# A change to a kernel

A Trainium2 kernel in Tile for eight cores. Each change is traced through the code before it is run; then its result is given, and at the end why.

## The inputs

From the reference program:

~~~python
kernel_name = 'mk_xattn_ffn_d1_seqx_r4_db638b'
~~~

The reference program's inputs, by name, type and shape, before any split over the cores:

~~~text
x: bfloat16 [16, 256, 256]
ctx_1024: bfloat16 [16, 256, 256]
L0_xattn_igate_kernel: bfloat16 [768, 8]
L0_xattn_igate_bias: bfloat16 [8]
L0_xattn_fgate_kernel: bfloat16 [768, 8]
L0_xattn_fgate_bias: bfloat16 [8]
L0_xattn_outnorm_weight: bfloat16 [8, 32]
L0_ffn_w12: bfloat16 [8, 1024, 256]
L0_ffn_w3: bfloat16 [8, 256, 512]
L0_ffn_gate_w: bfloat16 [8, 256]
~~~

## The kernel

This version passes the check below. Parts that the changes do not touch are left out, as marked.

~~~python
import math
from contextlib import ExitStack
import concourse.bass as bass
import concourse.tile as tile
from concourse import mybir
from concourse.libnrt import PhysicalAddress, get_dma_mask_from_physical, logical_to_physical_core_id
BF = mybir.dt.bfloat16
F32 = mybir.dt.float32
U32 = mybir.dt.uint32
I32 = mybir.dt.int32
ALU = mybir.AluOpType
ACT = mybir.ActivationFunctionType
AX = mybir.AxisListType
ENG = mybir.EngineType
GROUPS = [list(range(8))]
MESH = ("core_a", "core_b", "hbm")
C = 64
def input_shard_spec():
    return {
        "x": (MESH, None, None),
        "ctx_1024": (MESH, None, None),
        "L0_ffn_w12": (MESH, None, None),
        "L0_ffn_w3": (MESH, None, None),
    }
WEIGHT = {
# ... lines 26 to 259 left out
class Plan:
    LAT = {"P": 0.2, "A": 0.13, "D": 0.13, "G": 0.15}
    def __init__(self, banks, free):
        self.banks = {k: [0.0] * n for k, n in banks.items()}
        self.free = dict(free)
        self.ops, self.tiles, self.hints, self.boost = {}, {}, [], {}
    def op(self, name, eng, fn, deps=(), acq=(), uses=(), at=0.0, tail=0.0, every=False):
        assert name not in self.ops, name
        for tag, tile in acq:
            self.tiles[tile] = dict(tag=tag, users=set())
            uses = (*uses, tile)
        self.ops[name] = dict(eng=eng, fn=fn, deps=list(deps), acq=acq, uses=uses, at=at, tail=tail, every=every)
# ... lines 272 to 283 left out
        def path(n):
            if n not in memo:
                memo[n] = ops[n]["tail"] + min(ops[n]["eng"].values()) + 0.13 + max((path(m) for m in succ[n]), default=0.0)
            return memo[n]
# ... lines 288 to 307 left out
                    last = [end_ + 0.15 for u in o["uses"] for e_, end_ in self.tiles[u].get("last", {}).items() if e_ != e]
# ... lines 309 to 319 left out
            for tag, tile in o["acq"]:
# ... lines 321 to 323 left out
                self.tiles[tile]["slot"] = k
# ... lines 325 to 340 left out
def kernel(tc, ins, outs):
    nc = tc.nc
    V, S, G, T = nc.vector, nc.scalar, nc.gpsimd, nc.tensor
# ... lines 344 to 346 left out
    HL = 0.5 * math.log(32.0)
# ... lines 348 to 355 left out
    ):
        x_sb = cp.tile([128, 4, 256], BF, name="x_sb")
        c_sb = cp.tile([128, 4, 256], BF, name="c_sb")
        wraw = cp.tile([128, 2, 6, 8], BF, name="wraw")
        w12_sb = cp.tile([128, 8, 256], BF, name="w12_sb")
        w3_sb = cp.tile([128, 2, 512], BF, name="w3_sb")
        braw = cp.tile([48, 1], BF, name="braw")
        ow_sb = cp.tile([128, 256], BF, name="ow_sb")
        gw_sb = cp.tile([8, 256], BF, name="gw_sb")
# ... lines 365 to 384 left out
        dif = cp.tile([128, 128], F32, name="dif")
        iotaC = cp.tile([128, C], BF, name="iotaC")
        iota8 = cp.tile([128, 2, 8], F32, name="iota8")
        d16 = cp.tile([128, 16], F32, name="d16")
        ident = cp.tile([128, 128], BF, name="ident")
        identf = cp.tile([128, 128], F32, name="identf")
        neg = cp.tile([128, 4, 128], BF, name="neg")
        tri = cp.tile([128, 128], BF, name="tri")
        cen = cp.tile([128, 128], BF, name="cen")
        bm = cp.tile([128, 4], F32, name="bm")
        zero = cp.tile([128, 1], F32, name="zero")
        ones = cp.tile([128, 1], BF, name="ones")
        most = cp.tile([1, 2], I32, name="most")
        over = cp.tile([1, 1], I32, name="over")
        sel16 = cp.tile([128, 16], F32, name="sel16")
        sel = cp.tile([128, 16, 128], BF, name="sel")
        m2 = cp.tile([128, 256], BF, name="m2")
        wz = cp.tile([128, 2, 6, 48], BF, name="wz")
        bias = cp.tile([48, 1], F32, name="bias")
        v1 = cp.tile([128, 4, 8, 33], BF, name="v1")
        cTm = [cp.tile([128, 4, 2, 256], BF, name=f"cTm{b}") for b in range(2)]
        sb_ = [cp.tile([128, 2, 4, 33], BF, name=f"sb{b}") for b in range(2)]
        st6 = cp.tile([128, 4, 6], F32, name="st6")
        mv = cp.tile([128, 4, 2], F32, name="mv")
        lnv = cp.tile([128, 4], F32, name="lnv")
        rs = cp.tile([128, 4], F32, name="rs")
        q_sb = cp.tile([128, 4, 256], BF, name="q_sb")
        cT = [cp.tile([128, 2, 256], BF, name=f"cT{b}") for b in range(2)]
        qT = [cp.tile([128, 2, 256], BF, name=f"qT{b}") for b in range(2)]
        wT = [cp.tile([128, 1024], BF, name=f"wT{k}") for k in range(3)]
        wall = [cp.tile([128, 8, 1024], BF, name=f"wall{k}") for k in range(3)]
        af = cp.tile([16, 256], F32, name="af")
        mf = cp.tile([16, 256], F32, name="mf")
        ef = cp.tile([16, 256], F32, name="ef")
        lf = cp.tile([16, 256], F32, name="lf")
        cs = cp.tile([16, 256], F32, name="cs")
        av = cp.tile([16, 256], F32, name="av")
        mm = cp.tile([16, 256], F32, name="mm")
        rr = cp.tile([16, 4, 128], F32, name="rr")
        aT = cp.tile([128, 2, 16], F32, name="aT")
        wf = cp.tile([128, 4, 16], F32, name="wf")
        gsum = cp.tile([8, 1], F32, name="gsum")
        gwc = cp.tile([8, 256], F32, name="gwc")
        gwT = cp.tile([128, 2, 8], F32, name="gwT")
        o_sb = [cp.tile([128, 2, 256], BF, name=f"o_sb{b}") for b in range(2)]
        oall = [cp.tile([128, 8, 512], BF, name=f"oall{b}") for b in range(2)]
# ... lines 431 to 433 left out
        def send_weights(k):
            inc = cc.remote_dma_broadcast_einops(wall[k][:], wT[k][:], remote_sem=cc.sems[k], repeat="R p f -> S p R f")
            cc.wait_inc(cc.sems[k], inc, acquire=[wall[k][:]])
        def transp(ps, src, b):
            for dt in range(2):
                for st in range(2):
                    T.transpose(ps[:, dt, 128 * st : 128 * st + 128], src[:, 2 * b + st, 128 * dt : 128 * dt + 128], ident[:])
        def masked_keys(b, ks):
            for k in ks:
                G.tensor_copy(cTm[b][32 * k : 32 * k + 32, k], cT[b][32 * k : 32 * k + 32])
        wm = psM.tile([128, 512], F32, name="rt")[:, 0:128]
        def warm(n):
            for _ in range(int(n)):
                T.matmul(wm, ident[:], ident[:], start=True, stop=True, skip_group_check=True)
# ... lines 448 to 478 left out
        pc = [psA.tile([128, 2, 256], BF, name="pm") for _ in range(2)]
# ... lines 480 to 486 left out
        gp = psM.tile([48, 256], F32, name="yp")
# ... lines 488 to 492 left out
        H0 = psH.tile([128, 512], F32, name="H0")
        vp = [H0[:].rearrange("p (i c) -> p i c", i=2), psH.tile([128, 2, 256], F32, name="H1")[:]]
        pq_ = [psB.tile([128, 2, 256], BF, name="pq") for _ in range(2)]
# ... lines 496 to 500 left out
        pw = [psA.tile([128, 1024], BF, name="pm") for _ in range(2)]
# ... lines 502 to 514 left out
        V.tensor_scalar(mf[:], gp[0:16], bias[0:16], 0.0, ALU.add, ALU.min)
        S.activation(ef[:], af[:], ACT.Exp, scale=-1.0)
        S.activation(lf[:], ef[:], ACT.Ln, bias=1.0)
        V.tensor_scalar(neg[:], dif[:].unsqueeze(1).to_broadcast([128, 4, 128]), 0.0, -1e30, ALU.is_lt, ALU.mult)
        for i in range(4):
# ... lines 520 to 525 left out
        pw2 = psM.tile([128, 1024], BF, name="rt")
# ... lines 527 to 529 left out
        wm = psA.tile([128, 512], F32, name="pm")[:, 0:128]
        warm(14)
        masked_keys(0, range(4))
        send_weights(0)
        masked_keys(1, range(4))
        V.tensor_tensor_scan(cs[:], mf[:], lf[:], 0.0, ALU.add, ALU.subtract)
        V.scalar_tensor_tensor(av[:], gp[32:48], bias[32:48], cs[:], ALU.add, ALU.subtract)
        for j in range(2):
            S.copy(v1[:, 2 * j : 2 * j + 2, :, 0:32], vp[j].rearrange("p i (h d) -> p i h d", h=8))
        S.copy(wT[1][:], pw[1][:])
        S.copy(wT[2][:], pw2[:])
# ... lines 541 to 550 left out
        tps = psM.tile([128, 128], F32, name="yp")
        gps = tps[:, 96:112].rearrange("p (a e) -> p a e", a=2)
        tps = tps[:, 0:96].rearrange("p (a e) -> p a e", a=6)
        for dt in range(2):
            T.transpose(gps[:, dt], gwc[:, 128 * dt : 128 * dt + 128], identf[0:8, 0:8])
        for st in range(2):
            T.transpose(tps[:, st], av[:, 128 * st : 128 * st + 128], identf[0:16, 0:16])
        V.tensor_tensor_scan(mm[:], av[:], av[:], -3.0e38, ALU.max, ALU.max)
        V.tensor_scalar(aT[:], tps[:, 0:2], -HL, None, ALU.add)
        warm(13)
        V.tensor_copy(gwT[:], gps)
        V.tensor_copy(m2[0:16], mm[:])
        V.tensor_tensor(m2[32:48], mm[:], m2[0:16], ALU.subtract)
        x1 = cp.tile([128, 4, 256], F32, name="x1")
        xln = cp.tile([128, 4, 256], BF, name="xln")
        names = set()
        def sb(name, shape, dt=F32):
            return cp.tile(shape, dt, name=name)
        def tt(e, *args):
            {"D": V, "G": G}[e].tensor_tensor(*args)
        def copy(e, o_, i_):
            V.tensor_copy(o_, i_) if e == "D" else S.copy(o_, i_)
        plan = Plan(
# ... lines 574 to 577 left out
        ps = {}
        pools = {"pm": psA, "pq": psB, "H0": psH, "H1": psH, "rt": psM, "yp": psM}
        def opens(tag, key, shape, dt=F32):
            if tag == "H0":
                ps[key] = H0[:, 0:264].rearrange("p (h d) -> p h d", h=8) if len(shape) == 3 and shape[1] == 8 else H0[:].rearrange("p (i c) -> p i c", i=2)
                return ps[key]
            ps[key] = pools[tag].tile(shape, dt, name=tag)
            return ps[key]
        def idle(t):
            if t > 0.25 and "0.h03" not in ps and plan.banks["yp"][0] <= plan.free["P"]:
                w = psM.tile([128, 512], F32, name="yp")
                for _ in range(int(0.75 * t / 0.075)):
                    T.matmul(w[:, 0:128], ident[:], ident[:], start=True, stop=True, skip_group_check=True)
        plan.idle = idle
        ps["tps"] = tps
        M0 = mm[:, 127:128]
        plan.tiles["tps"] = dict(tag="yp", users=set(), slot=0)
        plan.banks["yp"][0] = math.inf
        def rr_(e, idle):
            V.tensor_scalar(rr[:, 0], av[:, 0:128], M0, HL, ALU.subtract, ALU.subtract)
            V.tensor_scalar(rr[:, 1], mm[:, 128:256], -1.0, M0, ALU.mult, ALU.add)
            V.scalar_tensor_tensor(rr[:, 2:4].rearrange("p a c -> p (a c)"), mm[:], -1.0, cs[:], ALU.mult, ALU.subtract)
        def rrT(e, idle):
            for st in range(4):
                T.transpose(tps[:, 2 + st], rr[:, st], identf[0:16, 0:16])
        op("rr", {"D": 0.74}, rr_)
        op("rrT", {"P": 0.15}, rrT, ["rr"], uses=["tps"])
        op("wf", {"A": 0.1}, lambda e, i: S.activation(wf[:], tps[:, 2:6], ACT.Exp), ["rrT"], uses=["tps"])
        op("wfm", {"D": 0.09}, lambda e, i: V.tensor_scalar(wf[:, 2:4], wf[:, 2:4], 4e12, None, ALU.min), ["wf"])
        def attention(b):
            q = f"{b}."
            hd = slice(8 * b, 8 * b + 8)
            v1s = sb(q + "v1s", [128, 8, 33], BF)
            hs = sb(q + "hs", [128, 8, 33], BF)
            D = [sb(f"{q}D{g}", [128, 4, 128], BF) for g in range(4)]
            Cm = [sb(f"{q}Cm{g}", [128, 4, 128], BF) for g in range(4)]
            op(
                q + "st1", {"D": 0.34, "G": 0.6},
                lambda e, i: tt(e, v1s[:], v1[:, 2 * b], wf[:, 0, hd].unsqueeze(2).to_broadcast([128, 8, 33]), ALU.mult), ["wf"],
            )
            def sp(e, idle):
                t = opens("yp", q + "sp", [128, 2, 4, 33])
                for dt in range(2):
                    T.matmul(t[:, dt], c_sb[:, 2 * b, 128 * dt : 128 * dt + 128], v1s[:, 4 * dt : 4 * dt + 4], start=True, stop=True)
            op(q + "sp", {"P": 0.14}, sp, [q + "st1"], acq=[("yp", q + "sp")])
            def sbm(e, idle):
                if e == "D":
                    V.tensor_tensor(
                        sb_[b][:], ps[q + "sp"][:], bm[:].unsqueeze(1).unsqueeze(3).to_broadcast([128, 2, 4, 33]), ALU.mult
                    )
                    return
                for k in range(4):
                    S.copy(sb_[b][32 * k : 32 * k + 32, :, k], ps[q + "sp"][32 * k : 32 * k + 32, :, k])
            op(q + "sbm", {"D": 0.34, "A": 0.44}, sbm, [q + "sp"], uses=[q + "sp"])
            def hp(e, idle):
                t = opens("yp", q + "hp", [128, 8, 33])
                for dt in range(2):
                    T.matmul(t[:, 4 * dt : 4 * dt + 4], qT[b][:, dt, 128:256], sb_[b][:, dt], start=True, stop=True)
            op(q + "hp", {"P": 0.14}, hp, [q + "sbm"], acq=[("yp", q + "hp")])
            op(
                q + "hs", {"D": 0.34},
                lambda e, i: V.tensor_tensor(
                    hs[:], ps[q + "hp"][:], wf[:, 1, hd].unsqueeze(2).to_broadcast([128, 8, 33]), ALU.mult
                ),
                [q + "hp"], uses=[q + "hp"],
            )
            for g in range(4):
                t, k = g // 2, g % 2
                sl = slice(128 * t, 128 * t + 128)
                def pm(e, idle, g=g, k=k, sl=sl):
                    p = opens("pm", f"{q}pm{g}", [128, 4, 128])
                    for j in range(4):
                        T.matmul(p[:, j], sel[:, 8 * b + 4 * k + j], m2[:, sl], start=(j == 0), stop=False, skip_group_check=True)
                    T.matmul(p[:], ident[:], neg[:], start=False, stop=True, skip_group_check=True)
                def pq(e, idle, g=g, k=k, sl=sl):
                    p = opens("pq", f"{q}pq{g}", [128, 4, 128])
                    for j in range(4):
                        T.matmul(p[:, j], cTm[b][:, j, k, sl], qT[b][:, k, sl], start=True, stop=True)
                def ex(e, idle, js, g=g, k=k, t=t):
                    for j in js:
                        bh = 8 * b + 4 * k + j
                        S.activation(D[g][:, j], ps[f"{q}pm{g}"][:, j], ACT.Exp, bias=aT[:, t, bh : bh + 1])
                def pv(e, idle, g=g, k=k, t=t):
                    if k == 0:
                        opens(f"H{t}", f"{q}H{t}", [128, 8, 33])
                    for j in range(4):
                        h = 4 * k + j
                        T.matmul(
                            ps[f"{q}H{t}"][:, h, 0:33], Cm[g][:, j], v1[:, 2 * b + t, h],
                            start=(h == 0), stop=(t == 0), skip_group_check=True,
                        )
                op(f"{q}pm{g}", {"P": 0.53}, pm, acq=[("pm", f"{q}pm{g}")])
                op(f"{q}pq{g}", {"P": 0.26}, pq, acq=[("pq", f"{q}pq{g}")])
                if b == 0:
                    op(f"{q}ex{g}", {"A": 1.0}, lambda e, i, ex=ex: ex(e, i, range(4)), [f"{q}pm{g}"], uses=[f"{q}pm{g}"])
                else:
                  op(f"{q}ey{g}", {"A": 0.5}, lambda e, i, ex=ex: ex(e, i, (0, 1)), [f"{q}pm{g}"], uses=[f"{q}pm{g}"])
                  op(f"{q}ex{g}", {"A": 0.5}, lambda e, i, ex=ex: ex(e, i, (2, 3)), [f"{q}ey{g}"], uses=[f"{q}pm{g}"])
                op(
                    f"{q}Cm{g}", {"D": 0.6}, lambda e, i, g=g: V.tensor_tensor(Cm[g][:], D[g][:], ps[f"{q}pq{g}"][:], ALU.mult),
                    [f"{q}ex{g}", f"{q}pq{g}"], uses=[f"{q}pq{g}"],
                )
                if k == 0:
                    op(f"{q}pv{g}", {"P": 0.12}, pv, [f"{q}Cm{g}"], acq=[(f"H{t}", f"{q}H{t}")])
                else:
                    op(f"{q}pv{g}", {"P": 0.12}, pv, [f"{q}Cm{g}", f"{q}pv{g - 1}"], uses=[f"{q}H{t}"])
            op(
                q + "st4", {"P": 0.14},
                lambda e, i: T.matmul(ps[q + "H1"][:, :, 0:33], ident[:], hs[:], start=False, stop=True, skip_group_check=True),
                [q + "hs", q + "pv3"], uses=[q + "H1"],
            )
            vr2, rh2 = sb(q + "vr", [128, 2, 8]), sb(q + "rh", [128, 2, 8])
            for t in range(2):
                r, i = f"{q}{t}.", 2 * b + t
                hk = f"{q}H{t}"
                n, ssq, lv = (sb(r + nm, [128, 8]) for nm in ("n", "ssq", "lv"))
                vr, rh = vr2[:, t], rh2[:, t]
                sq, hw = (sb(r + nm, [128, 8, 32]) for nm in ("sq", "hw"))
                t_ = sb(r + "t", [128, 256])
                done = q + ("st4" if t else "pv1")
                def n1(e, idle, n=n, hk=hk, t=t):
                    V.scalar_tensor_tensor(n[:], ps[hk][:, :, 32], -1.0, wf[:, 2 + t, hd], ALU.mult, ALU.max)
                op(r + "sq", {"A": 0.26}, lambda e, i, sq=sq, hk=hk: S.activation(sq[:], ps[hk][:, :, 0:32], ACT.Square), [done], uses=[hk])
                op(r + "n1", {"D": 0.08}, n1, [done, "wfm"], uses=[hk])
                op(
                    r + "hw", {"D": 0.34},
# ... lines 704 to 717 left out
                if b == 0:
                    op(r + "lv", {"A": 0.1}, lambda e, i, lv=lv, vr=vr: S.activation(lv[:], vr, ACT.Ln), [r + "vr"])
                    op(r + "rh", {"A": 0.1}, lambda e, i, lv=lv, rh=rh: S.activation(rh, lv[:], ACT.Exp, scale=-0.5), [r + "lv"])
                elif t == 1:
                    rsqrt(q + "rh", rh2, vr2, [128, 2, 8], [q + "0.vr", q + "1.vr"])
                op(
                    r + "t", {"D": 0.34} if b == 0 else {"D": 0.34, "G": 0.6},
                    lambda e, i, t_=t_, hw=hw, rh=rh: tt(
                        e, t_[:].rearrange("p (h d) -> p h d", h=8), hw[:], rh.unsqueeze(2).to_broadcast([128, 8, 32]), ALU.mult
                    ),
                    [r + "rh" if b == 0 else q + "rh", r + "hw"],
# ... lines 729 to 733 left out
        def rsqrt(name, y, v, shape, deps):
            t = sb(name + "_t", shape)
            yi = y[:].bitcast(I32)
            steps = [
                lambda e, i: V.tensor_scalar(yi, v[:].bitcast(I32), 1, None, ALU.logical_shift_right),
                lambda e, i: V.tensor_scalar(yi, yi, -1.0, float(0x5F3759DF), ALU.mult, ALU.add),
            ] + 2 * [
                lambda e, i: V.tensor_tensor(t[:], y[:], y[:], ALU.mult),
                lambda e, i: V.scalar_tensor_tensor(t[:], t[:], -0.5, v[:], ALU.mult, ALU.mult),
                lambda e, i: V.scalar_tensor_tensor(y[:], t[:], 1.5, y[:], ALU.add, ALU.mult),
            ]
            for k, fn in enumerate(steps):
                last = k == len(steps) - 1
                op(name if last else f"{name}_{k}", {"D": 0.08}, fn, deps)
                deps = [f"{name}_{k}"]
        GTAG = ("pq", "pq")
        YTAG = (("yp", "H1"), ("yp", "rt"))
        def router(b):
# ... lines 752 to 756 left out
            rs2, ve = sb(q + "rs2", [128, 2]), sb(q + "ve", [128, 2])
# ... lines 758 to 760 left out
            Gb, Gw = sb(q + "Gb", [128, 2, 8, C], BF), sb(q + "Gw", [128, 2, 8, C], BF)
            GT = sb(q + "GT", [128, 2, 4, 128], BF)
            for t in range(2):
                r, i = f"{q}{t}.", 2 * b + t
                def xps(e, idle, t=t, i=i):
                    if t == 0:
                        opens("rt", q + "rt", [128, 2, 256])
                    p = ps[q + "rt"]
                    for dt in range(2):
                        T.transpose(p[:, t, 128 * dt : 128 * dt + 128], x1[:, i, 128 * dt : 128 * dt + 128], identf[:])
                def stats(e, idle, t=t, i=i):
                    S.activation(junk[:], x1[:, i], ACT.Copy, scale=1.0 / 256.0, accum_out=mv2[:, t, 0:1])
                    S.activation(junk[:], x1[:, i], ACT.Square, scale=1.0 / 16.0, accum_out=mv2[:, t, 1:2])
# ... lines 774 to 782 left out
            def var(e, idle):
                V.tensor_tensor(ve[:], mv2[:, :, 0], mv2[:, :, 0], ALU.mult)
                V.tensor_tensor(ve[:], mv2[:, :, 1], ve[:], ALU.subtract)
                V.tensor_scalar(ve[:], ve[:], 0.0, 1e-5, ALU.max, ALU.add)
            op(q + "var", {"D": 0.36}, var, [q + "0.stats", q + "1.stats"])
            sc = lambda: ps[q + "rt"][:, 0, 0:32].rearrange("p (a e) -> p a e", a=4)
            def sps(e, idle):
                p = sc()
                for t in range(2):
                    for dt in range(2):
                        T.matmul(p[:, t], xT[:, t, dt], gwT[:, dt], start=(dt == 0), stop=(dt == 1), skip_group_check=True)
            def mxix(e, idle):
                for t in range(2):
                    V.max(mx[:, t], sc()[:, t])
                for t in range(2):
                    V.max_index(ix[:, t], mx[:, t], sc()[:, t])
            op(q + "sps", {"P": 0.93}, sps, [q + "0.xT", q + "1.xT"], uses=[q + "rt"])
            op(q + "mxix", {"D": 0.35}, mxix, [q + "sps"], uses=[q + "rt"])
            def mk1(e, idle):
                V.tensor_tensor(
                    mk[:], iota8[:].unsqueeze(2).to_broadcast([128, 2, 2, 8]),
                    ix[:, :, 0:2].unsqueeze(3).to_broadcast([128, 2, 2, 8]), ALU.is_equal,
                )
                V.tensor_tensor(msk[:], mk[:, :, 0], mk[:, :, 1], ALU.add)
# ... lines 807 to 826 left out
                def rs(e, idle):
                    S.activation(ve[:], ve[:], ACT.Ln)
                    S.activation(rs2[:], ve[:], ACT.Exp, scale=-0.5)
# ... lines 830 to 833 left out
                q + "nb", {"D": 0.08}, lambda e, i: V.scalar_tensor_tensor(nb[:], mv2[:, :, 0], -1.0, rs2[:], ALU.mult, ALU.mult),
                [q + "rs2"],
            )
            def xl(e, idle, t):
                if e == "D":
                    V.tensor_scalar(xln[:, 2 * b + t], x1[:, 2 * b + t], rs2[:, t : t + 1], nb[:, t : t + 1], ALU.mult, ALU.add)
                else:
                    S.activation(xln[:, 2 * b + t], x1[:, 2 * b + t], ACT.Identity, scale=rs2[:, t : t + 1], bias=nb[:, t : t + 1])
            for t in range(2):
                op(f"{q}{t}.xln", {"A": 0.49, "D": 0.32}, lambda e, i, t=t: xl(e, i, t), [q + "nb"])
            def dd_(e, idle):
                V.tensor_tensor(dd[:], mx[:, :, 1], mx[:, :, 0], ALU.subtract)
                V.tensor_tensor(dd[:], dd[:], rs2[:], ALU.mult)
            def pp_(e, idle):
                if b == 0:
                    V.tensor_scalar(dn[:], ee[:], 1.0, None, ALU.add)
                    V.reciprocal(pp[:, :, 0], dn[:])
                    V.tensor_tensor(pp[:, :, 1], ee[:], pp[:, :, 0], ALU.mult)
                else:
                    V.tensor_scalar(pp[:, :, 0], ee[:], -0.5, 0.5, ALU.mult, ALU.add)
                    V.tensor_scalar(pp[:, :, 1], ee[:], 0.5, 0.5, ALU.mult, ALU.add)
            def tw_(e, idle):
                V.tensor_tensor(tk[:], mk[:], pp[:].unsqueeze(3).to_broadcast([128, 2, 2, 8]), ALU.mult)
                V.tensor_tensor(tw[:], tk[:, :, 0], tk[:, :, 1], ALU.add)
# ... lines 858 to 870 left out
                def gtp(e, idle, t=t):
                    if t == 0:
                        opens(GTAG[b], q + "gtp", [128, 2, 4, 128], BF)
                    for p in range(4):
                        T.transpose(ps[q + "gtp"][:, t, p], Gw[:, t, 2 * p : 2 * p + 2].rearrange("p e c -> p (e c)"), ident[:])
# ... lines 876 to 881 left out
        def experts(b, Gb, GT, posm, tw):
            q = f"{b}."
            xg = sb(q + "xg", [128, 2, 4, 4, C], BF)
            for st in range(2):
                for dt in range(2):
                    g = f"{q}ga{st}{dt}"
                    tag = "pm" if dt == 0 else "pq"
                    def ga(e, idle, st=st, dt=dt, g=g, tag=tag):
                        p = opens(tag, g, [128, 4, 2, C])
                        T.matmul(p[:], xln[:, 2 * b + st, 128 * dt : 128 * dt + 128], Gb[:, st], start=True, stop=True)
                    def xgc(e, idle, st=st, dt=dt, g=g):
                        copy(e, xg[:, dt, :, 0:4:3] if st == 0 else xg[:, dt, :, 2:0:-1], ps[g][:])
                    op(g, {"P": 0.27}, ga, [f"{q}{st}.xln", f"{q}{st}.G"], acq=[(tag, g)])
                    op(f"{q}xg{st}{dt}", {"A": 0.48, "D": 0.6}, xgc, [g], uses=[g])
            for e_ in range(8):
                p, j = e_ // 2, e_ % 2
                def f1(e, idle, half, e_=e_, p=p, j=j):
                    tag = "pq" if half else "pm"
                    hp = opens(tag, f"{q}h{half}{e_}", [128, 4, 2 * C])
                    for ht in range(4):
                        for dt in range(2):
                            c0 = 512 * half + 128 * ht
                            T.matmul(
                                hp[:, ht], wall[dt][:, e_, c0 : c0 + 128],
                                xg[:, dt, p, 2 * j : 2 * j + 2].rearrange("p a c -> p (a c)"),
                                start=(dt == 0), stop=(dt == 1), skip_group_check=True,
                            )
                def f2(e, idle, e_=e_, p=p, j=j):
                    hid = ring("hid", f"{q}hid{e_}")
                    if j == 0:
                        opens(YTAG[b][p % 2], f"{q}yp{p}", [128, 2, 256])
                    for ht in range(4):
                        T.matmul(
                            ps[f"{q}yp{p}"][:, j], hid[:, ht], wall[2][:, e_, 256 * ht : 256 * ht + 256],
                            start=(ht == 0), stop=(ht == 3), skip_group_check=True,
                        )
# ... lines 918 to 938 left out
                else:
                    op(f"{q}y{e_}", {"P": 0.53}, f2, [f"{q}hd{e_}", f"{q}y{e_ - 1}"], uses=[f"{q}yp{p}", f"{q}hid{e_}"])
                    Y = sb(f"{q}Y{p}", [128, 2, 256], BF)
                    def sc(e, idle, p=p, Y=Y):
                        if p == 0:
                            opens(f"H{b}", q + "acc", [128, 2, 256])
                        for st in range(2):
                            T.matmul(
                                ps[q + "acc"][:, st], GT[:, st, p], Y[:, st],
                                start=(p == 0 and st == 0), stop=(p == 3), skip_group_check=True,
                            )
# ... lines 950 to 962 left out
            op(
                q + "o", {"D": 0.6},
                lambda e, i: V.tensor_tensor(o_sb[b][:], x1[:, 2 * b : 2 * b + 2], ps[q + "acc"][:], ALU.add),
                [q + "sc3", "rest"], uses=[q + "acc"],
            )
            op(q + "send", {"G": 0.3}, lambda e, i: send(b), [q + "o"], tail=8.0)
        pid = nc.sync.partition_id()
        def send(b):
            phys = lambda lg, arm: logical_to_physical_core_id(lg, arm.node_id_4, trn_type="TRN2")
            for arm in tc.SwitchCoreId([ENG.Pool], n=256):
                rank = arm.logical % 8
                first = arm.logical - rank
                dst = phys(first, arm)
                pa = PhysicalAddress.from_phys(dst)
                cc.remote_dma(
                    oall[b][:, rank], o_sb[b][:].rearrange("p i d -> p (i d)"),
                    remote_sem=cc.sems[3 + b], pid=pa.pnc, routing_id=pa.rid,
                    dma_engine_mask=get_dma_mask_from_physical(arm.pa.phys, dst),
                )
                if rank == 0:
                    inc = sum(bin(get_dma_mask_from_physical(phys(first + r, arm), dst)).count("1") for r in range(8))
                    cc.wait_inc(cc.sems[3 + b], inc, acquire=[oall[b][:]])
            ov = out[:, :, :].rearrange("(r b) (s p) d -> p r b s d", b=2, p=128)
            with tc.If(pid == 0):
                for r in range(8):
                    nc.sync.dma_start(out=ov[:, r, b], in_=oall[b][:, r].rearrange("p (i d) -> p i d", i=2))
        flat = lambda t: t[:].rearrange("p a b c -> p (a b c)")[:, 0 : 32 * C].rearrange("p (t k a c) -> p t k a c", t=2, k=8, a=2)
        F = dict(
# ... lines 991 to 993 left out
        def rest(e, idle):
            n = nc.values_load(over[0:1, 0:1], engines=[ENG.DVE, ENG.PE, ENG.Activation, ENG.Pool, ENG.SP])
            bank = lambda shape, dt=F32: psM.tile(shape, dt, name="rt")
            with tc.If(n > C):
                for b, (_, _, posm, tw) in enumerate((r0, r1)):
# ... lines 999 to 1001 left out
                    V.tensor_copy(F["tw"][:], tw[:])
                    for j in range(2):
                        V.tensor_scalar(F["pos"][:, 1, j::2], posm[:, 1, 1 - j :: 2], -float(C), None, ALU.add)
                        V.tensor_copy(F["tw"][:, 1, j::2], tw[:, 1, 1 - j :: 2])
# ... lines 1006 to 1013 left out
                    with tc.For_i(0, 8, 1) as k:
                        one = bass.ds(k, 1)
                        p = bank([128, 2, 2, C])
                        for dt in range(2):
                            for t in range(2):
                                T.matmul(
                                    p[:, dt, t], xln[:, 2 * b + t, 128 * dt : 128 * dt + 128], F["Gb"][:, t, one, t], start=True, stop=True,
                                    skip_group_check=True,
                                )
                        V.tensor_copy(F["xg"][:], p[:])
# ... lines 1024 to 1026 left out
                        V.tensor_copy(F["GT"][0 : 2 * C], p[0 : 2 * C])
# ... lines 1028 to 1048 left out
                        for t in range(2):
                            T.matmul(p[:, t], F["GT"][0 : 2 * C, t], F["y"][0 : 2 * C], start=True, stop=True, skip_group_check=True)
                        V.tensor_tensor(x1[:, 2 * b : 2 * b + 2], x1[:, 2 * b : 2 * b + 2], p[:], ALU.add)
        op("over", {"D": 0.08}, lambda e, i: V.tensor_reduce(over[:], most[:], AX.X, ALU.max), ["0.most", "1.most"])
        op(
            "rest", {"D": 0.5}, rest, ["over", "0.GT", "1.GT", "1.0.xln", "1.1.xln", "1.tw", "0.si0"],
            acq=[("rt", "rest")], every=True,
        )
        rings = {nm: [sb(f"{nm}{k}", [128, 4, 2 * C], BF) for k in range(4)] for nm in ("hid", "sl")}
        def ring(tag, tile):
            return rings[tag][plan.tiles[tile]["slot"]]
# ... lines 1060 to 1072 left out
~~~

## The check

Each version is built for the chip and then run in the instruction-level simulator with its race detector on. The run must end, and the outputs must be finite and agree with the reference within bounds. A version can fail by a data race, a semaphore race, a deadlock, NaN or inf, wrong values, a read of memory that it has not written, or a refusal by the build. The simulator fills memory that was never written with NaN and refuses most reads of bytes that still belong to an earlier tile. Tile gives a tile its slot at its first write; tiles of one tag take their slots in the order in which the code first writes them, while other ready work may be reordered; a deadlock over slots is found when the kernel is built. The race detector takes semaphore waits and drains, with what follows from them, as order. Queue order serves between TensorE's matmuls and transposes, except in the row-tile case below; on another engine it does not order a compute instruction's write after an earlier compute instruction's read, whatever the distance. It also counts as data races, when nothing orders them, two engines on one PSUM bank and 32-partition quadrant, reads included; two matmuls from different row tiles of one tiling mode into one bank and quadrant; and two Pool instructions in which different Q7 cores both read or both write the same 16 partitions, the cores being counted from each operand's start partition. A wait on an engine's compute instruction covers its earlier compute instructions. Most reads of SBUF or PSUM bytes last written under another tensor's name are refused, padding included.

## Change 1, to the kernel above

~~~diff
--- before.py
+++ after.py
@@ -421,6 +421,7 @@
         av = cp.tile([16, 256], F32, name="av")
         mm = cp.tile([16, 256], F32, name="mm")
         rr = cp.tile([16, 4, 128], F32, name="rr")
+        ig = cp.tile([16, 128], F32, name="ig")
         aT = cp.tile([128, 2, 16], F32, name="aT")
         wf = cp.tile([128, 4, 16], F32, name="wf")
         gsum = cp.tile([8, 1], F32, name="gsum")
@@ -438,9 +439,11 @@
             for dt in range(2):
                 for st in range(2):
                     T.transpose(ps[:, dt, 128 * st : 128 * st + 128], src[:, 2 * b + st, 128 * dt : 128 * dt + 128], ident[:])
-        def masked_keys(b, ks):
-            for k in ks:
-                G.tensor_copy(cTm[b][32 * k : 32 * k + 32, k], cT[b][32 * k : 32 * k + 32])
+        def masked_keys(t):
+            for b in range(2):
+                for k in range(4):
+                    rows, cols = slice(32 * k, 32 * k + 32), slice(128 * t, 128 * t + 128)
+                    G.tensor_copy(cTm[b][rows, k, :, cols], cT[b][rows, :, cols])
         wm = psM.tile([128, 512], F32, name="rt")[:, 0:128]
         def warm(n):
             for _ in range(int(n)):
@@ -515,6 +518,7 @@
         V.tensor_scalar(mf[:], gp[0:16], bias[0:16], 0.0, ALU.add, ALU.min)
         S.activation(ef[:], af[:], ACT.Exp, scale=-1.0)
         S.activation(lf[:], ef[:], ACT.Ln, bias=1.0)
+        S.activation(ig[:], gp[32:48, 128:256], ACT.Identity, bias=bias[32:48])
         V.tensor_scalar(neg[:], dif[:].unsqueeze(1).to_broadcast([128, 4, 128]), 0.0, -1e30, ALU.is_lt, ALU.mult)
         for i in range(4):
             for dt in range(2):
@@ -529,11 +533,25 @@
                 T.transpose(pw2[:, 256 * ht + 128 * j : 256 * ht + 128 * j + 128], w3_sb[:, j, 128 * ht : 128 * ht + 128], ident[:])
         wm = psA.tile([128, 512], F32, name="pm")[:, 0:128]
         warm(14)
-        masked_keys(0, range(4))
+        masked_keys(0)
         send_weights(0)
-        masked_keys(1, range(4))
-        V.tensor_tensor_scan(cs[:], mf[:], lf[:], 0.0, ALU.add, ALU.subtract)
-        V.scalar_tensor_tensor(av[:], gp[32:48], bias[32:48], cs[:], ALU.add, ALU.subtract)
+        masked_keys(1)
+        def forget(c):
+            first = cs[:, 127:128] if c.start else 0.0
+            V.tensor_tensor_scan(cs[:, c], mf[:, c], lf[:, c], first, ALU.add, ALU.subtract)
+            if c.start:
+                V.tensor_tensor(av[:, c], ig[:], cs[:, c], ALU.subtract)
+            else:
+                V.scalar_tensor_tensor(av[:, c], gp[32:48, c], bias[32:48], cs[:, c], ALU.add, ALU.subtract)
+        def largest(c):
+            V.tensor_tensor_scan(mm[:, c], av[:, c], av[:, c], mm[:, 127:128] if c.start else -3.0e38, ALU.max, ALU.max)
+        def m2_rows(c):
+            V.tensor_copy(m2[0:16, c], mm[:, c])
+            V.tensor_tensor(m2[32:48, c], mm[:, c], m2[0:16, c], ALU.subtract)
+        halves = [slice(0, 128), slice(128, 256)]
+        forget(halves[0])
+        largest(halves[0])
+        m2_rows(halves[0])
         for j in range(2):
             S.copy(v1[:, 2 * j : 2 * j + 2, :, 0:32], vp[j].rearrange("p i (h d) -> p i h d", h=8))
         S.copy(wT[1][:], pw[1][:])
@@ -553,14 +571,13 @@
         tps = tps[:, 0:96].rearrange("p (a e) -> p a e", a=6)
         for dt in range(2):
             T.transpose(gps[:, dt], gwc[:, 128 * dt : 128 * dt + 128], identf[0:8, 0:8])
-        for st in range(2):
-            T.transpose(tps[:, st], av[:, 128 * st : 128 * st + 128], identf[0:16, 0:16])
-        V.tensor_tensor_scan(mm[:], av[:], av[:], -3.0e38, ALU.max, ALU.max)
-        V.tensor_scalar(aT[:], tps[:, 0:2], -HL, None, ALU.add)
+        T.transpose(tps[:, 0], av[:, 0:128], identf[0:16, 0:16])
         warm(13)
+        V.tensor_scalar(aT[:, 0], tps[:, 0], -HL, None, ALU.add)
         V.tensor_copy(gwT[:], gps)
-        V.tensor_copy(m2[0:16], mm[:])
-        V.tensor_tensor(m2[32:48], mm[:], m2[0:16], ALU.subtract)
+        forget(halves[1])
+        largest(halves[1])
+        m2_rows(halves[1])
         x1 = cp.tile([128, 4, 256], F32, name="x1")
         xln = cp.tile([128, 4, 256], BF, name="xln")
         names = set()
@@ -600,103 +617,111 @@
         def rrT(e, idle):
             for st in range(4):
                 T.transpose(tps[:, 2 + st], rr[:, st], identf[0:16, 0:16])
+        op("avT", {"P": 0.05}, lambda e, i: T.transpose(tps[:, 1], av[:, 128:256], identf[0:16, 0:16]), uses=["tps"], at=13.8)
+        op("aT1", {"D": 0.08}, lambda e, i: V.tensor_scalar(aT[:, 1], tps[:, 1], -HL, None, ALU.add), ["avT"], uses=["tps"])
         op("rr", {"D": 0.74}, rr_)
         op("rrT", {"P": 0.15}, rrT, ["rr"], uses=["tps"])
         op("wf", {"A": 0.1}, lambda e, i: S.activation(wf[:], tps[:, 2:6], ACT.Exp), ["rrT"], uses=["tps"])
         op("wfm", {"D": 0.09}, lambda e, i: V.tensor_scalar(wf[:, 2:4], wf[:, 2:4], 4e12, None, ALU.min), ["wf"])
-        def attention(b):
-            q = f"{b}."
-            hd = slice(8 * b, 8 * b + 8)
-            v1s = sb(q + "v1s", [128, 8, 33], BF)
-            hs = sb(q + "hs", [128, 8, 33], BF)
+        def attention(z):
+            q = f"{z}."
+            sl = slice(128 * z, 128 * z + 128)
             D = [sb(f"{q}D{g}", [128, 4, 128], BF) for g in range(4)]
             Cm = [sb(f"{q}Cm{g}", [128, 4, 128], BF) for g in range(4)]
-            op(
-                q + "st1", {"D": 0.34, "G": 0.6},
-                lambda e, i: tt(e, v1s[:], v1[:, 2 * b], wf[:, 0, hd].unsqueeze(2).to_broadcast([128, 8, 33]), ALU.mult), ["wf"],
-            )
-            def sp(e, idle):
-                t = opens("yp", q + "sp", [128, 2, 4, 33])
-                for dt in range(2):
-                    T.matmul(t[:, dt], c_sb[:, 2 * b, 128 * dt : 128 * dt + 128], v1s[:, 4 * dt : 4 * dt + 4], start=True, stop=True)
-            op(q + "sp", {"P": 0.14}, sp, [q + "st1"], acq=[("yp", q + "sp")])
-            def sbm(e, idle):
-                if e == "D":
-                    V.tensor_tensor(
-                        sb_[b][:], ps[q + "sp"][:], bm[:].unsqueeze(1).unsqueeze(3).to_broadcast([128, 2, 4, 33]), ALU.mult
-                    )
-                    return
-                for k in range(4):
-                    S.copy(sb_[b][32 * k : 32 * k + 32, :, k], ps[q + "sp"][32 * k : 32 * k + 32, :, k])
-            op(q + "sbm", {"D": 0.34, "A": 0.44}, sbm, [q + "sp"], uses=[q + "sp"])
-            def hp(e, idle):
-                t = opens("yp", q + "hp", [128, 8, 33])
-                for dt in range(2):
-                    T.matmul(t[:, 4 * dt : 4 * dt + 4], qT[b][:, dt, 128:256], sb_[b][:, dt], start=True, stop=True)
-            op(q + "hp", {"P": 0.14}, hp, [q + "sbm"], acq=[("yp", q + "hp")])
-            op(
-                q + "hs", {"D": 0.34},
-                lambda e, i: V.tensor_tensor(
-                    hs[:], ps[q + "hp"][:], wf[:, 1, hd].unsqueeze(2).to_broadcast([128, 8, 33]), ALU.mult
-                ),
-                [q + "hp"], uses=[q + "hp"],
-            )
+            def state(u):
+                w = f"{q}{u}"
+                hd = slice(8 * u, 8 * u + 8)
+                v1s = sb(w + "v1s", [128, 8, 33], BF)
+                hs = sb(w + "hs", [128, 8, 33], BF)
+                op(
+                    w + "st1", {"D": 0.34, "G": 0.6},
+                    lambda e, i: tt(e, v1s[:], v1[:, 2 * u], wf[:, 0, hd].unsqueeze(2).to_broadcast([128, 8, 33]), ALU.mult), ["wf"],
+                )
+                def sp(e, idle):
+                    t = opens("yp", w + "sp", [128, 2, 4, 33])
+                    for dt in range(2):
+                        T.matmul(t[:, dt], c_sb[:, 2 * u, 128 * dt : 128 * dt + 128], v1s[:, 4 * dt : 4 * dt + 4], start=True, stop=True)
+                op(w + "sp", {"P": 0.14}, sp, [w + "st1"], acq=[("yp", w + "sp")])
+                def sbm(e, idle):
+                    if e == "D":
+                        V.tensor_tensor(
+                            sb_[u][:], ps[w + "sp"][:], bm[:].unsqueeze(1).unsqueeze(3).to_broadcast([128, 2, 4, 33]), ALU.mult
+                        )
+                        return
+                    for k in range(4):
+                        S.copy(sb_[u][32 * k : 32 * k + 32, :, k], ps[w + "sp"][32 * k : 32 * k + 32, :, k])
+                op(w + "sbm", {"D": 0.34, "A": 0.44}, sbm, [w + "sp"], uses=[w + "sp"])
+                def hp(e, idle):
+                    t = opens("yp", w + "hp", [128, 8, 33])
+                    for dt in range(2):
+                        T.matmul(t[:, 4 * dt : 4 * dt + 4], qT[u][:, dt, 128:256], sb_[u][:, dt], start=True, stop=True)
+                op(w + "hp", {"P": 0.14}, hp, [w + "sbm"], acq=[("yp", w + "hp")])
+                op(
+                    w + "hs", {"D": 0.34},
+                    lambda e, i: V.tensor_tensor(
+                        hs[:], ps[w + "hp"][:], wf[:, 1, hd].unsqueeze(2).to_broadcast([128, 8, 33]), ALU.mult
+                    ),
+                    [w + "hp"], uses=[w + "hp"],
+                )
+                op(
+                    w + "st4", {"P": 0.14},
+                    lambda e, i: T.matmul(ps[f"{q}H{u}"][:, :, 0:33], ident[:], hs[:], start=False, stop=True, skip_group_check=True),
+                    [w + "hs", f"{q}pv{2 * u + 1}"], uses=[f"{q}H{u}"],
+                )
             for g in range(4):
-                t, k = g // 2, g % 2
-                sl = slice(128 * t, 128 * t + 128)
-                def pm(e, idle, g=g, k=k, sl=sl):
+                u, k = g // 2, g % 2
+                def pm(e, idle, g=g, u=u, k=k):
                     p = opens("pm", f"{q}pm{g}", [128, 4, 128])
                     for j in range(4):
-                        T.matmul(p[:, j], sel[:, 8 * b + 4 * k + j], m2[:, sl], start=(j == 0), stop=False, skip_group_check=True)
+                        T.matmul(p[:, j], sel[:, 8 * u + 4 * k + j], m2[:, sl], start=(j == 0), stop=False, skip_group_check=True)
                     T.matmul(p[:], ident[:], neg[:], start=False, stop=True, skip_group_check=True)
-                def pq(e, idle, g=g, k=k, sl=sl):
+                def pq(e, idle, g=g, u=u, k=k):
                     p = opens("pq", f"{q}pq{g}", [128, 4, 128])
                     for j in range(4):
-                        T.matmul(p[:, j], cTm[b][:, j, k, sl], qT[b][:, k, sl], start=True, stop=True)
-                def ex(e, idle, js, g=g, k=k, t=t):
+                        T.matmul(p[:, j], cTm[u][:, j, k, sl], qT[u][:, k, sl], start=True, stop=True)
+                def ex(e, idle, js, g=g, u=u, k=k):
                     for j in js:
-                        bh = 8 * b + 4 * k + j
-                        S.activation(D[g][:, j], ps[f"{q}pm{g}"][:, j], ACT.Exp, bias=aT[:, t, bh : bh + 1])
-                def pv(e, idle, g=g, k=k, t=t):
+                        bh = 8 * u + 4 * k + j
+                        S.activation(D[g][:, j], ps[f"{q}pm{g}"][:, j], ACT.Exp, bias=aT[:, z, bh : bh + 1])
+                def pv(e, idle, g=g, u=u, k=k):
                     if k == 0:
-                        opens(f"H{t}", f"{q}H{t}", [128, 8, 33])
+                        opens(f"H{u}", f"{q}H{u}", [128, 8, 33])
                     for j in range(4):
                         h = 4 * k + j
                         T.matmul(
-                            ps[f"{q}H{t}"][:, h, 0:33], Cm[g][:, j], v1[:, 2 * b + t, h],
-                            start=(h == 0), stop=(t == 0), skip_group_check=True,
+                            ps[f"{q}H{u}"][:, h, 0:33], Cm[g][:, j], v1[:, 2 * u + z, h],
+                            start=(h == 0), stop=(z == 0), skip_group_check=True,
                         )
                 op(f"{q}pm{g}", {"P": 0.53}, pm, acq=[("pm", f"{q}pm{g}")])
                 op(f"{q}pq{g}", {"P": 0.26}, pq, acq=[("pq", f"{q}pq{g}")])
-                if b == 0:
+                if z == 0:
                     op(f"{q}ex{g}", {"A": 1.0}, lambda e, i, ex=ex: ex(e, i, range(4)), [f"{q}pm{g}"], uses=[f"{q}pm{g}"])
                 else:
-                  op(f"{q}ey{g}", {"A": 0.5}, lambda e, i, ex=ex: ex(e, i, (0, 1)), [f"{q}pm{g}"], uses=[f"{q}pm{g}"])
+                  op(f"{q}ey{g}", {"A": 0.5}, lambda e, i, ex=ex: ex(e, i, (0, 1)), [f"{q}pm{g}", "aT1"], uses=[f"{q}pm{g}"])
                   op(f"{q}ex{g}", {"A": 0.5}, lambda e, i, ex=ex: ex(e, i, (2, 3)), [f"{q}ey{g}"], uses=[f"{q}pm{g}"])
                 op(
                     f"{q}Cm{g}", {"D": 0.6}, lambda e, i, g=g: V.tensor_tensor(Cm[g][:], D[g][:], ps[f"{q}pq{g}"][:], ALU.mult),
                     [f"{q}ex{g}", f"{q}pq{g}"], uses=[f"{q}pq{g}"],
                 )
                 if k == 0:
-                    op(f"{q}pv{g}", {"P": 0.12}, pv, [f"{q}Cm{g}"], acq=[(f"H{t}", f"{q}H{t}")])
+                    op(f"{q}pv{g}", {"P": 0.12}, pv, [f"{q}Cm{g}"], acq=[(f"H{u}", f"{q}H{u}")])
                 else:
-                    op(f"{q}pv{g}", {"P": 0.12}, pv, [f"{q}Cm{g}", f"{q}pv{g - 1}"], uses=[f"{q}H{t}"])
-            op(
-                q + "st4", {"P": 0.14},
-                lambda e, i: T.matmul(ps[q + "H1"][:, :, 0:33], ident[:], hs[:], start=False, stop=True, skip_group_check=True),
-                [q + "hs", q + "pv3"], uses=[q + "H1"],
-            )
+                    op(f"{q}pv{g}", {"P": 0.12}, pv, [f"{q}Cm{g}", f"{q}pv{g - 1}"], uses=[f"{q}H{u}"])
+            if z:
+                state(0)
+                state(1)
             vr2, rh2 = sb(q + "vr", [128, 2, 8]), sb(q + "rh", [128, 2, 8])
             for t in range(2):
-                r, i = f"{q}{t}.", 2 * b + t
+                r, i = f"{q}{t}.", 2 * t + z
+                hd = slice(8 * t, 8 * t + 8)
                 hk = f"{q}H{t}"
                 n, ssq, lv = (sb(r + nm, [128, 8]) for nm in ("n", "ssq", "lv"))
                 vr, rh = vr2[:, t], rh2[:, t]
                 sq, hw = (sb(r + nm, [128, 8, 32]) for nm in ("sq", "hw"))
                 t_ = sb(r + "t", [128, 256])
-                done = q + ("st4" if t else "pv1")
-                def n1(e, idle, n=n, hk=hk, t=t):
-                    V.scalar_tensor_tensor(n[:], ps[hk][:, :, 32], -1.0, wf[:, 2 + t, hd], ALU.mult, ALU.max)
+                done = f"{q}{t}st4" if z else f"{q}pv{2 * t + 1}"
+                def n1(e, idle, n=n, hk=hk, hd=hd):
+                    V.scalar_tensor_tensor(n[:], ps[hk][:, :, 32], -1.0, wf[:, 2 + z, hd], ALU.mult, ALU.max)
                 op(r + "sq", {"A": 0.26}, lambda e, i, sq=sq, hk=hk: S.activation(sq[:], ps[hk][:, :, 0:32], ACT.Square), [done], uses=[hk])
                 op(r + "n1", {"D": 0.08}, n1, [done, "wfm"], uses=[hk])
                 op(
@@ -715,17 +740,17 @@
                     lambda e, i, vr=vr, ssq=ssq, n=n: V.scalar_tensor_tensor(vr, ssq[:], 1.0 / 32.0, n[:], ALU.mult, ALU.add),
                     [r + "red", r + "n4"],
                 )
-                if b == 0:
+                if z == 0:
                     op(r + "lv", {"A": 0.1}, lambda e, i, lv=lv, vr=vr: S.activation(lv[:], vr, ACT.Ln), [r + "vr"])
                     op(r + "rh", {"A": 0.1}, lambda e, i, lv=lv, rh=rh: S.activation(rh, lv[:], ACT.Exp, scale=-0.5), [r + "lv"])
                 elif t == 1:
                     rsqrt(q + "rh", rh2, vr2, [128, 2, 8], [q + "0.vr", q + "1.vr"])
                 op(
-                    r + "t", {"D": 0.34} if b == 0 else {"D": 0.34, "G": 0.6},
+                    r + "t", {"D": 0.34} if z == 0 else {"D": 0.34, "G": 0.6},
                     lambda e, i, t_=t_, hw=hw, rh=rh: tt(
                         e, t_[:].rearrange("p (h d) -> p h d", h=8), hw[:], rh.unsqueeze(2).to_broadcast([128, 8, 32]), ALU.mult
                     ),
-                    [r + "rh" if b == 0 else q + "rh", r + "hw"],
+                    [r + "rh" if z == 0 else q + "rh", r + "hw"],
                 )
                 op(
                     r + "x1", {"D": 0.34, "G": 0.6},
@@ -761,7 +786,7 @@
             Gb, Gw = sb(q + "Gb", [128, 2, 8, C], BF), sb(q + "Gw", [128, 2, 8, C], BF)
             GT = sb(q + "GT", [128, 2, 4, 128], BF)
             for t in range(2):
-                r, i = f"{q}{t}.", 2 * b + t
+                r, i = f"{q}{t}.", 2 * t + b
                 def xps(e, idle, t=t, i=i):
                     if t == 0:
                         opens("rt", q + "rt", [128, 2, 256])
@@ -836,9 +861,9 @@
             )
             def xl(e, idle, t):
                 if e == "D":
-                    V.tensor_scalar(xln[:, 2 * b + t], x1[:, 2 * b + t], rs2[:, t : t + 1], nb[:, t : t + 1], ALU.mult, ALU.add)
+                    V.tensor_scalar(xln[:, 2 * t + b], x1[:, 2 * t + b], rs2[:, t : t + 1], nb[:, t : t + 1], ALU.mult, ALU.add)
                 else:
-                    S.activation(xln[:, 2 * b + t], x1[:, 2 * b + t], ACT.Identity, scale=rs2[:, t : t + 1], bias=nb[:, t : t + 1])
+                    S.activation(xln[:, 2 * t + b], x1[:, 2 * t + b], ACT.Identity, scale=rs2[:, t : t + 1], bias=nb[:, t : t + 1])
             for t in range(2):
                 op(f"{q}{t}.xln", {"A": 0.49, "D": 0.32}, lambda e, i, t=t: xl(e, i, t), [q + "nb"])
             def dd_(e, idle):
@@ -888,7 +913,7 @@
                     tag = "pm" if dt == 0 else "pq"
                     def ga(e, idle, st=st, dt=dt, g=g, tag=tag):
                         p = opens(tag, g, [128, 4, 2, C])
-                        T.matmul(p[:], xln[:, 2 * b + st, 128 * dt : 128 * dt + 128], Gb[:, st], start=True, stop=True)
+                        T.matmul(p[:], xln[:, 2 * st + b, 128 * dt : 128 * dt + 128], Gb[:, st], start=True, stop=True)
                     def xgc(e, idle, st=st, dt=dt, g=g):
                         copy(e, xg[:, dt, :, 0:4:3] if st == 0 else xg[:, dt, :, 2:0:-1], ps[g][:])
                     op(g, {"P": 0.27}, ga, [f"{q}{st}.xln", f"{q}{st}.G"], acq=[(tag, g)])
@@ -962,7 +987,7 @@
                         op(f"{q}sc{p}", {"P": 0.27}, sc, d + [f"{q}sc{p - 1}"], uses=[q + "acc"])
             op(
                 q + "o", {"D": 0.6},
-                lambda e, i: V.tensor_tensor(o_sb[b][:], x1[:, 2 * b : 2 * b + 2], ps[q + "acc"][:], ALU.add),
+                lambda e, i: V.tensor_tensor(o_sb[b][:], x1[:, b::2], ps[q + "acc"][:], ALU.add),
                 [q + "sc3", "rest"], uses=[q + "acc"],
             )
             op(q + "send", {"G": 0.3}, lambda e, i: send(b), [q + "o"], tail=8.0)
@@ -985,7 +1010,7 @@
             ov = out[:, :, :].rearrange("(r b) (s p) d -> p r b s d", b=2, p=128)
             with tc.If(pid == 0):
                 for r in range(8):
-                    nc.sync.dma_start(out=ov[:, r, b], in_=oall[b][:, r].rearrange("p (i d) -> p i d", i=2))
+                    nc.sync.dma_start(out=ov[:, r, :, b], in_=oall[b][:, r].rearrange("p (i d) -> p i d", i=2))
         flat = lambda t: t[:].rearrange("p a b c -> p (a b c)")[:, 0 : 32 * C].rearrange("p (t k a c) -> p t k a c", t=2, k=8, a=2)
         F = dict(
             pos=sb("Fpos", [128, 2, 8]), tw=sb("Ftw", [128, 2, 8], BF), GT=sb("FGT", [128, 2, 128], BF), y=sb("Fy", [128, 256], BF),
@@ -1017,7 +1042,7 @@
                         for dt in range(2):
                             for t in range(2):
                                 T.matmul(
-                                    p[:, dt, t], xln[:, 2 * b + t, 128 * dt : 128 * dt + 128], F["Gb"][:, t, one, t], start=True, stop=True,
+                                    p[:, dt, t], xln[:, 2 * t + b, 128 * dt : 128 * dt + 128], F["Gb"][:, t, one, t], start=True, stop=True,
                                     skip_group_check=True,
                                 )
                         V.tensor_copy(F["xg"][:], p[:])
@@ -1048,10 +1073,10 @@
                         p = bank([128, 2, 256])
                         for t in range(2):
                             T.matmul(p[:, t], F["GT"][0 : 2 * C, t], F["y"][0 : 2 * C], start=True, stop=True, skip_group_check=True)
-                        V.tensor_tensor(x1[:, 2 * b : 2 * b + 2], x1[:, 2 * b : 2 * b + 2], p[:], ALU.add)
+                        V.tensor_tensor(x1[:, b::2], x1[:, b::2], p[:], ALU.add)
         op("over", {"D": 0.08}, lambda e, i: V.tensor_reduce(over[:], most[:], AX.X, ALU.max), ["0.most", "1.most"])
         op(
-            "rest", {"D": 0.5}, rest, ["over", "0.GT", "1.GT", "1.0.xln", "1.1.xln", "1.tw", "0.si0"],
+            "rest", {"D": 0.7}, rest, ["over", "0.GT", "1.GT", "1.0.xln", "1.1.xln", "1.tw", "0.si0"],
             acq=[("rt", "rest")], every=True,
         )
         rings = {nm: [sb(f"{nm}{k}", [128, 4, 2 * C], BF) for k in range(4)] for nm in ("hid", "sl")}
~~~

### Trace

1. Hunks in order.
 - `ig`, [16,128] F32, 512 bytes per partition.
 - `masked_keys(t)` copies one 128-column half for both `b` and four `k`.
 - A ScalarE read of `gp[32:48, 128:256]` into `ig`.
 - `forget`, `largest`, `m2_rows` run per half on `cs`, `av`, `mm`, `m2`.
 - `tps[:, 0]` and `aT[:, 0]` stay in the prefix; `avT` and `aT1` become plan ops on the "yp" bank.
 - `attention(z)`: z is the sequence half, u or t the batch; `state(u)` is made for z=1 only; tags pm, pq, H0, H1, yp.
 - Router, experts, rest: index `2*t+b`, slice `b::2`.
 - Output DMA uses `ov[:, r, :, b]`; the cost of "rest" becomes 0.7.

2. Masked keys. Call 0 writes `cTm[b][32k:32k+32, k, :, 0:128]` for b=0,1, k=0..3; call 1 writes columns 128:256. Together they make the old full copies, with shape [32,2,128] on both sides. Is `cT[1]` written before call 0, which now comes earlier for it? Formerly its copy stood after only `masked_keys(0, ...)` and `send_weights(0)`, and neither writes `cT[1]`, so its producer is already earlier in the code. Different Q7 cores on one partition group? Input and output both start at 32k for a given k, so the same cores serve the same rows in each half. This closes.

3. `ig`. Input and bias are both partitions 32 to 47, output 0 to 15, all F32. The Trainium skill gives ScalarE PSUM reads and an affine with a per-partition bias. VectorE also reads that bank in the `mf` line. Could the two readers collide? Tile serializes a same-bank pair on two engines. `ig` is read only by `forget(halves[1])`, under its own name, after its full write.

4. Why `ig` is needed: `tps = psM.tile(..., name="yp")` takes the tag that `gp` has. The late half of the input gate no longer reads `gp`: `V.tensor_tensor(av[:, c], ig[:], cs[:, c], ALU.subtract)`. The early half reads `gp` in `forget(halves[0])`, before the tps call. So no stale read of `gp` is left after its slot passes on.

5. Scans by hand. Half 0 starts at 0.0 and fills `cs[:, 0:128]`; half 1 starts from `cs[:, 127:128]`, which is the carried state, so the sum continues. `mm` starts at -3.0e38, then from `mm[:, 127:128]`; the running maximum continues. The initial column lies outside the output half and is written earlier. VectorE queue order is not enough for that read, but Tile places the semaphore for a read after a write. Inputs start at partition 0; `m2[32:48, c]` takes two inputs at partition 0, so no two-quadrant pair arises. After both halves every column of `cs`, `av`, `mm` and rows 0:16 and 32:48 of `m2` are written.

6. `aT`. `aT[:, 0]` is written before any plan op. For z=1, `ey` lists "aT1" and `ex` lists `ey`, so bias `aT[:, 1, bh]` has its writer earlier. `avT` writes `tps[:, 1]` from `av[:, 128:256]`, emitted after `forget(halves[1])`. Shapes: 16 rows of 128 become [128,16], matching the slice.

7. Can another "yp" tile open before `aT1` has read `tps`? Both ops carry `uses=["tps"]`, and `plan.banks["yp"][0] = math.inf` holds the bank until the plan frees it. The freeing lines are partly left out (run); the printed registration is the one "rrT" and "wf" use. Of the other bytes of the bank, `gps` and `tps[:, 0]` are read in the prefix; transposes overwrite their own columns and nothing accumulates there, so a cleared bit does no harm.

8. Attention index check. z=0, u=0, g=0: `sel[:, 0+j]`, `m2[:, 0:128]`, `cTm[0][:, j, 0, 0:128]`, `v1[:, 0, j]`. z=0, g=3: u=1, k=1, `sel[:, 12+j]`, `v1[:, 2, 4+j]`. z=1, g=3: `m2[:, 128:256]`, `v1[:, 3, 4+j]`, `aT[:, 1, 12+j]`. These equal the old entries for batch u, half z. `state(u)` uses `c_sb[:, 2u]`, `v1[:, 2u]`, `wf[:, 0, hd]`, `qT[u][:, dt, 128:256]`: the carry from first half to second. Its closures bind u by call.

9. Accumulation in H banks. `start=(h == 0)` in `pv` with k=0 clears the bank's bits; the other heads overwrite their columns; `st4` then adds 264 columns with start=False. It waits on `pv{2u+1}`, which waits on `pv{2u}`. For z=1 both H0 and H1 get a carry, and `done` is "1.0st4" or "1.1st4", the names made by `w + "st4"`. For z=0 `done` is pv1 or pv3. `n1` binds `hd=hd`. The lines from 704 to 717 and 729 to 733 are left out and not judged.

10. Slots. Now 1.H0 waits for `1.0hp`, which needs "yp". Can "0.yp0" hold yp while waiting for H0? Its contents go through an SBUF tile `Y` before `sc` opens "0.acc" in H0, so yp need not wait for H0. A cycle remains conceivable if 0.acc took H0 before 1.H0, since "0.o" waits on "rest" and that on 1.GT. But 0.acc lies behind router 0, the gathers, f1, f2 and Y, while `1.pv0` needs pm, pq, ex, Cm and the release of 0.H0; the long chain behind `1.pv0` raises its `path`. The choosing lines are left out (run), so this stays a small risk.

11. Downstream. Attention writes i=2t+z. Router reads x1 at 2t+b, writes xln there; experts read `xln[:, 2 * st + b`. `x1[:, 0::2]` is indices 0,2 and `x1[:, 1::2]` is 1,3, both [128,2,256], matching `acc` and `o_sb[b]`, whose middle axis is now batch. `ov` has axes p,r,b,s,d, so `ov[:, r, :, b]` is [128, 2 batches, 256] at half b: the right place, and the two halves are disjoint in DRAM. In rest, `p[:, t]` adds to index 2t+b, matching `xln[:, 2 * t + b`. Tokens are regrouped, but each expert row returns to its own token through `GT`.

12. Remaining places. Space grows by 512 bytes; v1s and hs are still two each. Op names such as "1.0sp" are distinct from "1.0.x1". The semaphores of both sends are untouched.

13. Weighing: no printed line yields a race, a stale read or a wrong index. The riskiest access is `aT1`'s late read of the yp bank, closed by `uses=["tps"]` and by "aT1" in the deps of `ey`; next is the H0 order of step 10. The forecast is a pass, with a little doubt left for the scheduling and the unseen lines of attention.

Verdict before the run: it passes the check (chance of passing: 81 in 100).

### Result

The version passed the check.

## Why change 1 passed

A near version deadlocked:

~~~text
concourse.bass_interp.DeadlockException: Deadlock detected!
Tile yp_411 (needed by I-412, InstMatmult from kernel.py::568) is waiting for a slot of tag 'yp' (without tag= or offset=, a tile's tag is its name) of pool 'psM' (bufs=1); all of that tag's slots are held by yp_288.
If the tiles on a line above must be live at the same time, raise bufs= for their tag or give some of them another tag.
Core 0, ins I-413, InstMatmult from kernel.py::568 deadlocked waiting for instruction I-412, InstMatmult from kernel.py::568 to start in instruction I-413
[cut]
~~~

From that version to this one:

~~~diff
--- before.py
+++ after.py
@@ -422,4 +422,5 @@
         mm = cp.tile([16, 256], F32, name="mm")
         rr = cp.tile([16, 4, 128], F32, name="rr")
+        ig = cp.tile([16, 128], F32, name="ig")
         aT = cp.tile([128, 2, 16], F32, name="aT")
         wf = cp.tile([128, 4, 16], F32, name="wf")
@@ -518,4 +519,5 @@
         S.activation(ef[:], af[:], ACT.Exp, scale=-1.0)
         S.activation(lf[:], ef[:], ACT.Ln, bias=1.0)
+        S.activation(ig[:], gp[32:48, 128:256], ACT.Identity, bias=bias[32:48])
         V.tensor_scalar(neg[:], dif[:].unsqueeze(1).to_broadcast([128, 4, 128]), 0.0, -1e30, ALU.is_lt, ALU.mult)
         for i in range(4):
@@ -538,5 +540,8 @@
             first = cs[:, 127:128] if c.start else 0.0
             V.tensor_tensor_scan(cs[:, c], mf[:, c], lf[:, c], first, ALU.add, ALU.subtract)
-            V.scalar_tensor_tensor(av[:, c], gp[32:48, c], bias[32:48], cs[:, c], ALU.add, ALU.subtract)
+            if c.start:
+                V.tensor_tensor(av[:, c], ig[:], cs[:, c], ALU.subtract)
+            else:
+                V.scalar_tensor_tensor(av[:, c], gp[32:48, c], bias[32:48], cs[:, c], ALU.add, ALU.subtract)
         def largest(c):
             V.tensor_tensor_scan(mm[:, c], av[:, c], av[:, c], mm[:, 127:128] if c.start else -3.0e38, ALU.max, ALU.max)
~~~

The place that could most easily have broken is the "yp" tag of pool `psM`, which has one slot. `gp = psM.tile([48, 256], F32, name="yp")` holds it until its last reader, and `tps = psM.tile([128, 128], F32, name="yp")` needs it next. Tiles of one tag take the slot in code order, and `tc.manual_schedule` fixes VectorE's order, so every VectorE read of `gp` must stand before VectorE's first read of what the transposes write into `tps`/`gps`.

In this version `forget(halves[1])` is called after those transposes, but it reads `ig`: `V.tensor_tensor(av[:, c], ig[:], cs[:, c], ALU.subtract)`. `S.activation(ig[:], gp[32:48, 128:256], ACT.Identity, bias=bias[32:48])` takes the second half out of PSUM early, and `forget(halves[0])` also precedes the `tps` call.

The near version read `gp[32:48, c]` in both halves. Its message says that yp_411, needed by matmult I-412, waits for the only slot of 'yp' (bufs=1), held by yp_288. The message places I-412 and I-413 on line 568; the near version is five lines shorter above that place, so this is line 573 of the passing file, `T.transpose(gps[:, dt], ...)`, and yp_411 is `tps`. The holder yp_288 is then `gp`, whose late read is what the lines that differ take away. The transposes waited for `gp`'s release, and that release needed a VectorE read placed behind the `aT[:, 0]` and `gwT` instructions, which read what the transposes write. The wait for the slot comes from the message, with the order of first writes from the check's text. The cycle is found at build, so no program reaches a chip.

The trace in hindsight. Step 4 decided it: the late half "no longer reads `gp`", and the early half reads it before `tps`. That is what the near version lacked, though the step feared a "stale read", where the message shows a wait for the slot. Step 13 ranked `aT1`'s late read and the H0 order as riskiest; the nearest danger was step 4's. No conclusion of a step is false, but step 5's "Inputs start at partition 0" is too wide: it holds for the scans and for `m2_rows`, while the early half's `scalar_tensor_tensor` takes `gp[32:48, c]` and `bias[32:48]` at partition 32. Its only SBUF tensor input is `cs`, so no pair of SBUF tensor inputs in two quadrants arises there either.

Recounted: `ig` is 128 × 4 = 512 bytes; eight heads of 33 make 264 columns; z=1, g=3 gives `v1[:, 3, 4+j]` and `aT[:, 1, 12+j]`. Steps 7 and 10 leaned on left-out lines of run, and step 9 left some of attention unjudged. The pass settles the H0 and yp slot order for this build, and the outputs of the unseen lines within the check's bounds.

To carry over. When work that reads a PSUM tile is split and one part moved later, check that no read of that tile stands, by data or in its engine's fixed order, behind work that needs the next tile of the same tag where the tag has one slot; copying the late part to SBUF beforehand keeps the order sound.
